# Re-slotting of the one-hot builds in the ScalarE loop of the edge stage

A Trainium2 kernel in raw Bass, reviewed for correctness before it was run.

## The reference

~~~python
import numpy as np
import jax
import jax.numpy as jnp
def _softmax(x, axis=-1):
    return jax.nn.softmax(x, axis=axis)
def _gelu(x):
    return jax.nn.gelu(x, approximate=True)
def _silu(x):
    return jax.nn.silu(x)
def _sigmoid(x):
    return jax.nn.sigmoid(x)
def _layernorm(x, axis=-1, eps=1e-05):
    m = jnp.mean(x, axis=axis, keepdims=True)
    v = jnp.var(x, axis=axis, keepdims=True)
    return (x - m) / jnp.sqrt(v + eps)
def _scatter_add(tgt, idx, src, axis=0):
    return tgt.at[idx].add(src)
def _segment_sum(src, seg, n):
    return jax.ops.segment_sum(src, seg, n)
kernel_name = 'mk_gps_d1_gnn_r32_e1087d'
def setup_inputs(seed: int=0):
    np.random.seed(seed)
    _w = jnp.asarray
    def _rec_inputs():
        import jax
        import jax.numpy as jnp
        _gk = jax.random.key(seed)
        x = -0.0003713 + 1 * jax.random.normal(jax.random.fold_in(_gk, 1), (3125, 256), jnp.float32)
        src = jax.random.randint(jax.random.fold_in(_gk, 2), (50000,), 0, 3125, jnp.int32)
        dst = jax.random.randint(jax.random.fold_in(_gk, 3), (50000,), 0, 3125, jnp.int32)
        _o = jnp.argsort(dst, stable=True)
        src = src[_o]
        dst = dst[_o]
        edge_attr_16 = 0.000398945 + 1.00003 * jax.random.normal(jax.random.fold_in(_gk, 11), (50000, 16), jnp.float32)
        edge_type_3 = jax.random.randint(jax.random.fold_in(_gk, 13), (50000,), 0, 3, jnp.int32)
        node_type_6 = jax.random.randint(jax.random.fold_in(_gk, 14), (3125,), 0, 6, jnp.int32)
        return (x, src, dst, edge_attr_16, edge_type_3, node_type_6)
    x, src, dst, edge_attr_16, edge_type_3, node_type_6 = _rec_inputs()
    def _L0_gnn_setup():
        import jax, jax.numpy as jnp
        import numpy as np
        N, E = (50000, 12500)
        IN_DIM = OUT_DIM = 256
        H, DK = (8, 32)
        NT, ET = (6, 3)
        LN_EPS = 1e-05
        def _type_proj(x, node_types, W, b):
            y_all = jnp.einsum('ni,tio->tno', x, W) + b[:, None, :]
            return y_all[node_types, jnp.arange(x.shape[0])]
        def _forward(node_features, edge_index, node_types, edge_types, Wk, bk, Wq, bq, Wv, bv, relation_pri, Wa, Wm, ln_g, ln_b):
            n = node_features.shape[0]
            K = _type_proj(node_features, node_types, Wk, bk).reshape(n, H, DK)
            Q = _type_proj(node_features, node_types, Wq, bq).reshape(n, H, DK)
            V = _type_proj(node_features, node_types, Wv, bv).reshape(n, H, DK)
            src, tgt = (edge_index[0], edge_index[1])
            Ks, Qt, Vs = (K[src], Q[tgt], V[src])
            inv_sqrt_dk = 1.0 / np.sqrt(DK).astype(np.float32)
            msgs = jnp.zeros((edge_types.shape[0], H, DK), jnp.float32)
            for t in range(ET):
                mask = edge_types == t
                Ke = jnp.einsum('ehd,dk->ehk', Ks, Wa[t])
                Ve = jnp.einsum('ehd,dk->ehk', Vs, Wm[t])
                scores = jnp.sum(Ke * Qt, -1) * inv_sqrt_dk * relation_pri[t]
                scores = jnp.where(mask[:, None], scores, -jnp.inf)
                w = jax.nn.softmax(scores, axis=0)
                msgs = msgs + jnp.where(mask[:, None, None], w[..., None] * Ve, 0.0)
            agg = jax.ops.segment_sum(msgs.reshape(-1, OUT_DIM), tgt, num_segments=n)
            out = agg + node_features
            mu = jnp.mean(out, -1, keepdims=True)
            var = jnp.var(out, -1, keepdims=True)
            return (out - mu) * jax.lax.rsqrt(var + LN_EPS) * ln_g + ln_b
        key = jax.random.key(seed)
        ks = jax.random.split(key, 16)
        glorot = lambda k, shape: jax.random.normal(k, shape, jnp.float32) * np.sqrt(2.0 / (shape[-2] + shape[-1]))
        return {'node_features': jax.random.normal(ks[0], (N, IN_DIM), jnp.float32), 'edge_index': jax.random.randint(ks[1], (2, E), 0, N, jnp.int32), 'edge_features': jax.random.normal(ks[2], (E, 16), jnp.float32), 'node_types': jax.random.randint(ks[3], (N,), 0, NT, jnp.int32), 'edge_types': jax.random.randint(ks[4], (E,), 0, ET, jnp.int32), 'Wk': glorot(ks[5], (NT, IN_DIM, OUT_DIM)), 'bk': jnp.zeros((NT, OUT_DIM), jnp.float32), 'Wq': glorot(ks[6], (NT, IN_DIM, OUT_DIM)), 'bq': jnp.zeros((NT, OUT_DIM), jnp.float32), 'Wv': glorot(ks[7], (NT, IN_DIM, OUT_DIM)), 'bv': jnp.zeros((NT, OUT_DIM), jnp.float32), 'relation_pri': jnp.ones((ET, H), jnp.float32), 'Wa': glorot(ks[8], (ET, DK, DK)), 'Wm': glorot(ks[9], (ET, DK, DK)), 'ln_g': jnp.ones((OUT_DIM,), jnp.float32), 'ln_b': jnp.zeros((OUT_DIM,), jnp.float32)}
    _L0_gnn_all = _L0_gnn_setup()
    _L0_gnn_in = {k: v for k, v in _L0_gnn_all.items() if k in ('Wk', 'bk', 'Wq', 'bq', 'Wv', 'bv', 'relation_pri', 'Wa', 'Wm', 'ln_g', 'ln_b')}
    del _L0_gnn_all
    def _L0_mix_setup():
        import jax, jax.numpy as jnp
        import numpy as np
        N, F, C, H = (32, 128, 256, 8)
        D = C // H
        EPS_ATTN = 1e-06
        EPS_LN = 1e-05
        def layer_norm(x, g, b):
            mu = jnp.mean(x, axis=-1, keepdims=True)
            var = jnp.var(x, axis=-1, keepdims=True)
            return (x - mu) * jax.lax.rsqrt(var + EPS_LN) * g + b
        key = jax.random.key(seed)
        ks = jax.random.split(key, 8)
        s = 1.0 / np.sqrt(C)
        return {'x': jax.random.normal(ks[0], (N, F, C), jnp.float32), 'Wqkv': jax.random.uniform(ks[1], (3 * C, C), jnp.float32, -s, s), 'ln1_g': jnp.ones((C,), jnp.float32), 'ln1_b': jnp.zeros((C,), jnp.float32), 'W1': jax.random.uniform(ks[2], (C, C), jnp.float32, -s, s), 'b1': jax.random.uniform(ks[3], (C,), jnp.float32, -s, s), 'W2': jax.random.uniform(ks[4], (C, C), jnp.float32, -s, s), 'b2': jax.random.uniform(ks[5], (C,), jnp.float32, -s, s), 'ln2_g': jnp.ones((C,), jnp.float32), 'ln2_b': jnp.zeros((C,), jnp.float32)}
    _L0_mix_all = _L0_mix_setup()
    _L0_mix_in = {k: v for k, v in _L0_mix_all.items() if k in ('Wqkv', 'ln1_g', 'ln1_b', 'W1', 'b1', 'W2', 'b2', 'ln2_g', 'ln2_b')}
    del _L0_mix_all
    def _L0_ffn_setup():
        import jax, jax.numpy as jnp
        import numpy as np
        B, S, D = (8, 128, 256)
        H = 4 * D
        CAPACITY = 0.5
        key = jax.random.key(seed)
        ks = jax.random.split(key, 6)
        x = jax.random.normal(ks[0], (B, S, D), dtype=jnp.float32)
        attention_mask = jnp.zeros((B, 1, 1, S), dtype=jnp.float32)
        wr = jax.random.normal(ks[1], (D, 1), dtype=jnp.float32) * 0.02
        br = jnp.zeros((1,), dtype=jnp.float32)
        w1 = jax.random.normal(ks[2], (D, H), dtype=jnp.float32) * 0.02
        b1 = jnp.zeros((H,), dtype=jnp.float32)
        w2 = jax.random.normal(ks[3], (H, D), dtype=jnp.float32) * 0.02
        b2 = jnp.zeros((D,), dtype=jnp.float32)
        return {'x': x, 'attention_mask': attention_mask, 'wr': wr, 'br': br, 'w1': w1, 'b1': b1, 'w2': w2, 'b2': b2}
    _L0_ffn_all = _L0_ffn_setup()
    _L0_ffn_in = {k: v for k, v in _L0_ffn_all.items() if k in ('attention_mask', 'wr', 'br', 'w1', 'b1', 'w2', 'b2')}
    del _L0_ffn_all
    return {'x': x, 'src': src, 'dst': dst, 'edge_attr_16': edge_attr_16, 'edge_type_3': edge_type_3, 'node_type_6': node_type_6, 'L0_gnn_Wk': _L0_gnn_in['Wk'], 'L0_gnn_bk': _L0_gnn_in['bk'], 'L0_gnn_Wq': _L0_gnn_in['Wq'], 'L0_gnn_bq': _L0_gnn_in['bq'], 'L0_gnn_Wv': _L0_gnn_in['Wv'], 'L0_gnn_bv': _L0_gnn_in['bv'], 'L0_gnn_relation_pri': _L0_gnn_in['relation_pri'], 'L0_gnn_Wa': _L0_gnn_in['Wa'], 'L0_gnn_Wm': _L0_gnn_in['Wm'], 'L0_gnn_ln_g': _L0_gnn_in['ln_g'], 'L0_gnn_ln_b': _L0_gnn_in['ln_b'], 'L0_mix_Wqkv': _L0_mix_in['Wqkv'], 'L0_mix_ln1_g': _L0_mix_in['ln1_g'], 'L0_mix_ln1_b': _L0_mix_in['ln1_b'], 'L0_mix_W1': _L0_mix_in['W1'], 'L0_mix_b1': _L0_mix_in['b1'], 'L0_mix_W2': _L0_mix_in['W2'], 'L0_mix_b2': _L0_mix_in['b2'], 'L0_mix_ln2_g': _L0_mix_in['ln2_g'], 'L0_mix_ln2_b': _L0_mix_in['ln2_b'], 'L0_ffn_attention_mask': _L0_ffn_in['attention_mask'], 'L0_ffn_wr': _L0_ffn_in['wr'], 'L0_ffn_br': _L0_ffn_in['br'], 'L0_ffn_w1': _L0_ffn_in['w1'], 'L0_ffn_b1': _L0_ffn_in['b1'], 'L0_ffn_w2': _L0_ffn_in['w2'], 'L0_ffn_b2': _L0_ffn_in['b2']}
def reference(x, src, dst, edge_attr_16, edge_type_3, node_type_6, L0_gnn_Wk, L0_gnn_bk, L0_gnn_Wq, L0_gnn_bq, L0_gnn_Wv, L0_gnn_bv, L0_gnn_relation_pri, L0_gnn_Wa, L0_gnn_Wm, L0_gnn_ln_g, L0_gnn_ln_b, L0_mix_Wqkv, L0_mix_ln1_g, L0_mix_ln1_b, L0_mix_W1, L0_mix_b1, L0_mix_W2, L0_mix_b2, L0_mix_ln2_g, L0_mix_ln2_b, L0_ffn_attention_mask, L0_ffn_wr, L0_ffn_br, L0_ffn_w1, L0_ffn_b1, L0_ffn_w2, L0_ffn_b2):
    import jax
    import jax.numpy as jnp
    def _L0_gnn_ref(node_features, edge_index, edge_features, node_types, edge_types, Wk, bk, Wq, bq, Wv, bv, relation_pri, Wa, Wm, ln_g, ln_b):
        import jax, jax.numpy as jnp
        import numpy as np
        N, E = (50000, 12500)
        IN_DIM = OUT_DIM = 256
        H, DK = (8, 32)
        NT, ET = (6, 3)
        LN_EPS = 1e-05
        def _type_proj(x, node_types, W, b):
            y_all = jnp.einsum('ni,tio->tno', x, W) + b[:, None, :]
            return y_all[node_types, jnp.arange(x.shape[0])]
        def _forward(node_features, edge_index, node_types, edge_types, Wk, bk, Wq, bq, Wv, bv, relation_pri, Wa, Wm, ln_g, ln_b):
            n = node_features.shape[0]
            K = _type_proj(node_features, node_types, Wk, bk).reshape(n, H, DK)
            Q = _type_proj(node_features, node_types, Wq, bq).reshape(n, H, DK)
            V = _type_proj(node_features, node_types, Wv, bv).reshape(n, H, DK)
            src, tgt = (edge_index[0], edge_index[1])
            Ks, Qt, Vs = (K[src], Q[tgt], V[src])
            inv_sqrt_dk = 1.0 / np.sqrt(DK).astype(np.float32)
            msgs = jnp.zeros((edge_types.shape[0], H, DK), jnp.float32)
            for t in range(ET):
                mask = edge_types == t
                Ke = jnp.einsum('ehd,dk->ehk', Ks, Wa[t])
                Ve = jnp.einsum('ehd,dk->ehk', Vs, Wm[t])
                scores = jnp.sum(Ke * Qt, -1) * inv_sqrt_dk * relation_pri[t]
                scores = jnp.where(mask[:, None], scores, -jnp.inf)
                w = jax.nn.softmax(scores, axis=0)
                msgs = msgs + jnp.where(mask[:, None, None], w[..., None] * Ve, 0.0)
            agg = jax.ops.segment_sum(msgs.reshape(-1, OUT_DIM), tgt, num_segments=n)
            out = agg + node_features
            mu = jnp.mean(out, -1, keepdims=True)
            var = jnp.var(out, -1, keepdims=True)
            return (out - mu) * jax.lax.rsqrt(var + LN_EPS) * ln_g + ln_b
        return _forward(node_features, edge_index, node_types, edge_types, Wk, bk, Wq, bq, Wv, bv, relation_pri, Wa, Wm, ln_g, ln_b)
    def _L0_mix_ref(x, Wqkv, ln1_g, ln1_b, W1, b1, W2, b2, ln2_g, ln2_b):
        import jax, jax.numpy as jnp
        import numpy as np
        N, F, C, H = (32, 128, 256, 8)
        D = C // H
        EPS_ATTN = 1e-06
        EPS_LN = 1e-05
        def layer_norm(x, g, b):
            mu = jnp.mean(x, axis=-1, keepdims=True)
            var = jnp.var(x, axis=-1, keepdims=True)
            return (x - mu) * jax.lax.rsqrt(var + EPS_LN) * g + b
        n, f, c = x.shape
        qkv = jnp.einsum('nfc,oc->nfo', x, Wqkv)
        q, k, v = jnp.split(qkv, 3, axis=-1)
        q = q.reshape(n, f, H, D)
        k = k.reshape(n, f, H, D)
        v = v.reshape(n, f, H, D)
        q = jax.nn.elu(q) + 1.0
        k = jax.nn.elu(k) + 1.0
        kv = jnp.einsum('nshd,nshm->nhmd', k, v)
        ksum = jnp.sum(k, axis=1)
        z = 1.0 / (jnp.einsum('nlhd,nhd->nlh', q, ksum) + EPS_ATTN)
        t = jnp.einsum('nlhd,nhmd,nlh->nlhm', q, kv, z)
        t = t.reshape(n, f, c)
        x1 = layer_norm(t + x, ln1_g, ln1_b)
        h = jax.nn.gelu(jnp.einsum('nfc,oc->nfo', x1, W1) + b1, approximate=False)
        y = jnp.einsum('nfc,oc->nfo', h, W2) + b2
        return layer_norm(y + x1, ln2_g, ln2_b)
    def _L0_ffn_ref(x, attention_mask, wr, br, w1, b1, w2, b2):
        import jax, jax.numpy as jnp
        import numpy as np
        B, S, D = (8, 128, 256)
        H = 4 * D
        CAPACITY = 0.5
        b, s, d = x.shape
        weights = (jnp.einsum('bsd,do->bso', x, wr) + br)[..., 0]
        k = max(1, int(CAPACITY * s))
        kk = k - 1 if k > 1 else 1
        _, idx = jax.lax.top_k(weights, k)
        sel_idx = idx[:, :kk]
        sel = jnp.take_along_axis(x, sel_idx[:, :, None], axis=1)
        h = jax.nn.gelu(jnp.einsum('bkd,dh->bkh', sel, w1) + b1)
        y = jnp.einsum('bkh,hd->bkd', h, w2) + b2
        w_sel = jnp.take_along_axis(weights, sel_idx, axis=1)
        y = y * w_sel[..., None]
        batch_idx = jnp.arange(b)[:, None]
        processed = jnp.zeros_like(x).at[batch_idx, sel_idx].set(y)
        return processed + x
    edge_index = jnp.stack([src, dst])
    xn = _layernorm(x, axis=-1)
    x = x + _L0_gnn_ref(xn, edge_index, edge_attr_16, node_type_6, edge_type_3, L0_gnn_Wk, L0_gnn_bk, L0_gnn_Wq, L0_gnn_bq, L0_gnn_Wv, L0_gnn_bv, L0_gnn_relation_pri, L0_gnn_Wa, L0_gnn_Wm, L0_gnn_ln_g, L0_gnn_ln_b) + _L0_mix_ref(xn[None], L0_mix_Wqkv, L0_mix_ln1_g, L0_mix_ln1_b, L0_mix_W1, L0_mix_b1, L0_mix_W2, L0_mix_b2, L0_mix_ln2_g, L0_mix_ln2_b)[0]
    x = x + _L0_ffn_ref(_layernorm(x, axis=-1)[None], L0_ffn_attention_mask, L0_ffn_wr, L0_ffn_br, L0_ffn_w1, L0_ffn_b1, L0_ffn_w2, L0_ffn_b2)[0]
    return x
_drawn_inputs = setup_inputs
def setup_inputs(seed=0):
    import zlib
    import numpy as np
    out = dict(_drawn_inputs(seed))
    spreads = {'L0_gnn_bk': (0.0, 2.0),
     'L0_gnn_bq': (0.0, 2.0),
     'L0_gnn_bv': (0.0, 2.0),
     'L0_gnn_relation_pri': (1.0, 0.6),
     'L0_gnn_ln_g': (1.0, 0.2),
     'L0_gnn_ln_b': (0.0, 0.1),
     'L0_mix_ln1_g': (1.0, 0.2),
     'L0_mix_ln1_b': (0.0, 0.1),
     'L0_mix_ln2_g': (1.0, 0.2),
     'L0_mix_ln2_b': (0.0, 0.1),
     'L0_ffn_b1': (0.0, 0.8),
     'L0_ffn_b2': (0.0, 0.8)}
    factors = {'L0_gnn_Wk': 8.0,
     'L0_gnn_Wq': 8.0,
     'L0_gnn_Wv': 8.0,
     'L0_gnn_Wa': 8.0,
     'L0_gnn_Wm': 8.0,
     'L0_mix_Wqkv': 8.0,
     'L0_mix_b1': 8.0,
     'L0_mix_b2': 4.842,
     'L0_ffn_wr': 7.819,
     'L0_ffn_w1': 8.0,
     'L0_ffn_w2': 8.0}
    for name, (base, spread) in spreads.items():
        noise = np.random.default_rng([zlib.crc32(name.encode()), seed]).standard_normal(out[name].shape)
        drawn = base * np.exp(spread * noise) if base else spread * noise
        out[name] = jnp.asarray(drawn.astype(out[name].dtype))
    for name, factor in factors.items():
        out[name] = (out[name] * factor).astype(out[name].dtype)
    return out
~~~

## The kernel before

This version passed the check below.

Parts that the change does not touch are left out, as marked.

~~~python
from contextlib import ExitStack
import numpy as np
import concourse.bass as bass
import concourse.mybir as mybir
F32 = mybir.dt.float32
I32 = mybir.dt.int32
BF16 = mybir.dt.bfloat16
ALU = mybir.AluOpType
ACT = mybir.ActivationFunctionType
AX = mybir.AxisListType.X
RMAX = bass.bass_isa.ReduceOp.max
ds = bass.ds
P = 128
N, D = 3125, 256
C = D // P
H, DK = 8, 32
NTY, ETY = 6, 3
TH = ETY * H
NT = -(-N // P)
NP = NT * P
LAST = N - (NT - 1) * P
NS = (N + NTY * (P - 1)) // P
E = 50000
EG = 4
BT = 2 * EG
NB = -(-E // (P * BT))
ET = NB * BT
NG = ET // EG
NHG = 2 * NG
RING = 6
QRING = 4
WN = 21
KW = WN * ETY
NPASS = -(-N // (2 * WN))
ERAW = -(-ET // P)
SEG = 5 * 2
NCH = -(-NG // SEG)
F = 4 * D
FJ = F // P
KSEL = max(1, int(0.5 * N)) - 1
EPS_LN, EPS_ATTN = 1e-5, 1e-6
BIG = -3.0e38
EMPTY = -1.0e30
BITS, ROUNDS = 4, 8
def build(nc, a, out):
    def scratch(name, shape, dt=F32):
        return nc.dram_tensor(name, shape, dt, kind="Internal").ap()
# ... lines 48 to 56 left out
    with ExitStack() as ctx:
        def sb(name, shape, dt=F32):
            return ctx.enter_context(nc.sbuf_tensor(name, shape, dt))
# ... lines 60 to 258 left out
        psum = ctx.enter_context(nc.psum_tensor("ps", [P, 8 * 512], F32))
        ps = [psum[:, i * 512:(i + 1) * 512] for i in range(8)]
        stage_sems, stage_no, settled = [], [0], [None]
        def sem(name):
            stage_sems.append(nc.alloc_semaphore(name=f"s{stage_no[0]}_{name}"))
# ... lines 264 to 356 left out
        N_VEC = 2 + 1 + len(vec_names) + 8
# ... lines 358 to 912 left out
                    dve.tensor_tensor(tab_kv[:, ds(t.k, 1), :], ps[1 + t.k][:, :].rearrange("p (a o) -> p a o", a=1),
                                      kv_bias[:, ds(ty, 1), :], ALU.add).then_inc(g_kvc[t.k], 1)
                    seen(dve, g_qp, t.at(-2))
                    seen(dve, g_q, t)
                    settle(dve)
                    dve.tensor_tensor(qT[:, t.k, :].rearrange("p (o n) -> p o n", n=P),
                                      ps[3][:, 0:C * P].rearrange("p (o n) -> p o n", n=P),
                                      q_bias[:, ds(ty, 1), :].rearrange("p a (o n) -> p (a o) n", n=1)
                                      .to_broadcast([P, C, P]), ALU.add).then_inc(g_qc[t.k], 1)
                dve.wait_ge(s_bias, 16 * (2 * NTY + 1))
                flat(NS, kv_out)
                cm = Chain(dve, vmx)
                def shift(t):
                    if t is None:
                        return
                    seen(dve, m_r1, t)
                    seen(dve, m_xh, t.at(-2))
                    dve.scalar_tensor_tensor(nmr[:, t.k:t.k + 1], mvs[:, t.k, 0:1], -1.0, rss[:, t.k, 0:1], ALU.mult, ALU.mult
                                             ).then_inc(m_rs[t.k], 1)
                def elu(t):
                    seen(dve, m_t, t.at(-2))
                    seen(dve, m_exp, t)
                    dve.scalar_tensor_tensor(qf[:, t.k, :], ps[t.k][:, 0:D], 0.0, qexp[:, t.k, :], ALU.max, ALU.add
                                             ).then_inc(m_kf[t.k], 1)
                def attend(t):
                    if t is None:
                        return
                    t3d = ps[2 + t.k][:, 0:C * 132].rearrange("p (c m) -> p c m", c=C)
                    seen(dve, m_t, t)
                    seen(dve, m_xh, t.at(-2))
                    cm(dve.tensor_scalar(den[:, t.k, :].rearrange("p (c h) -> p c h", c=C), t3d[:, :, P:P + 4], EPS_ATTN, None,
                                         ALU.add))
                    cm(dve.reciprocal(den[:, t.k, :], den[:, t.k, :]))
                    cm(dve.tensor_tensor(tx[:, t.k, :].rearrange("p (c h d) -> p c h d", c=C, d=DK),
                                         t3d[:, :, 0:P].rearrange("p c (h d) -> p c h d", d=DK),
                                         den[:, t.k, :].rearrange("p (c h d) -> p c h d", c=C, d=1).to_broadcast([P, C, 4, DK]),
                                         ALU.mult))
                    cm(dve.tensor_tensor(tx[:, t.k, :], tx[:, t.k, :], rows[:, t.t, :], ALU.add))
                    cm(dve.bn_stats(sts[:, t.k, :], tx[:, t.k, :]))
                    dve.bn_aggr(mvs[:, t.k, :], sts[:, t.k, :]).then_inc(m_tx[t.k], 1)
                def residual(t):
                    if t is None:
                        return
                    seen(dve, m_y, t)
                    seen(dve, m_out, t.at(-2))
                    cm(dve.tensor_tensor(x2m[:, t.k, :], ps[6 + t.k][:, 0:D], vecs["L0_mix_b2"][:, :], ALU.add))
                    cm(dve.bn_stats(sts[:, 2 + t.k, :], x2m[:, t.k, :]))
                    dve.bn_aggr(mvs[:, 2 + t.k, :], sts[:, 2 + t.k, :]).then_inc(m_c[t.k], 1)
                def finish(t):
                    if t is None:
                        return
                    seen(dve, m_c, t)
                    cm(dve.scalar_tensor_tensor(x2m[:, t.k, :], x2m[:, t.k, :], mvs[:, 2 + t.k, 0:1], vecs["L0_mix_ln2_g"][:, :],
                                                ALU.subtract, ALU.mult))
                    seen(dve, m_r2, t)
                    seen(dve, m_st, t.at(-2), 16)
                    dve.scalar_tensor_tensor(mo[:, t.k, :], x2m[:, t.k, :], rss[:, 2 + t.k, 0:1], vecs["L0_mix_ln2_b"][:, :],
                                             ALU.mult, ALU.add).then_inc(m_out[t.k], 1)
                def mix(t):
                    shift(t.at(-2))
                    if t.t < NT:
                        elu(t)
                    residual(t.at(-5))
                    attend(t.at(-1))
                    finish(t.at(-6))
                flat(NT, mix, more=6)
        new_stage()
        got = [sem(f"rows_in{k}") for k in range(RING)]
        qin = [sem(f"q_window_in{k}") for k in range(QRING)]
        bc, ab, oh, oc, qd, pr, sc, ms, yd, ye, ud, ue = (sem(n) for n in (
            "keys_spread", "distances", "onehotT", "onehot", "q_rows", "products", "scores", "messages",
            "rows_summed", "rows_kept", "sums_ps", "sums_kept"))
        gp, s_ni, s_im, s_nk = sem("gaps"), sem("slots_counted"), sem("slots_numbered"), sem("keys_negated")
        mk, mxd, mT, mr, mB, sbt, exd, zz, ws = (sem(n) for n in (
            "marked", "maxima", "maxima_turned", "maxima_known", "maxima_spread", "subtracted", "exponentials",
            "totals", "weights"))
        s_ed, s_zk = sem("edge_consts"), sem("totals_kept")
        vd = sem("edge_step")
        fb_a, fb_b, fb_c, fb_d, fb_e, fb_f1, fb_g = (sem(n) for n in (
            "fb_index", "fb_rows", "fb_scores", "fb_v_kept", "fb_maxima", "fb_spread", "fb_totals"))
        fb_h, fb_i, fb_j, fb_k, fb_l, fb_v1, fb_v2, fb_v3 = (sem(n) for n in (
            "fb_v_in", "fb_messages", "fb_sums", "fb_added", "fb_row_index", "fb_step", "fb_step_2", "fb_step_3"))
        fb_n, fb_o, fb_p, fb_f2 = sem("fb_exps"), sem("fb_sum_all"), sem("fb_start"), sem("fb_window_step")
        keys_ps = ps[0][:, 0:2 * P]
        mT_ps = ps[1][0:TH, 0:P]
        mB_ps = ps[1][:, P:P + TH]
        z_ps = ps[1][0:4 * TH, 160:160 + NB]
        sum_ps = ps[2][:, 0:2 * P]
        qr_ps = [psum[:, (4 + 2 * u) * 512:(6 + 2 * u) * 512] for u in range(2)]
        def in_range(g):
            return 0 <= g < NG
        def passes_of(eng):
            return eng.value_load(npass_i[0:1, 0:1], min_val=1, max_val=NPASS)
        with nc.Block() as block:
            @block.sync
            def _(sp):
                def q_window(g):
                    s, u = g % QRING, g // QRING
                    at_least(sp, qd, g - QRING + 1)
                    for hg in range(2):
                        at = sp.value_load(base_q[0:1, 2 * g + hg:2 * g + hg + 1], min_val=0, max_val=ETY * (NP - KW // ETY - 1))
                        sp.dma_start(qwin[64 * hg:64 * hg + 64, s, :], q_rows[ds(at, 64), :]).then_inc(qin[s], 16)
                q_window(0)
                q_window(1)
                for g in range(2, NG):
                    q_window(g)
                n = passes_of(sp)
                with sp.If(n > 1):
                    sp.wait_ge(fb_d, 16 * (NB + 1))
                    sp.wait_ge(fb_p, 1)
                    with sp.Fori(0, NPASS) as r:
                        for hg in range(2):
                            with sp.Fori(0, NB) as b:
                                sp.wait_ge(fb_k, (2 * r + hg) * NB + b + 1)
                                settle(sp)
                                sp.dma_start(fb_v.rearrange("p k d -> p (k d)"),
                                             v_d[ds(b, 1), :, :].rearrange("b p d -> p (b d)")).then_inc(fb_h, 16)
            @block.gpsimd
            def _(pool):
                def rows_of(g):
                    s = g % RING
                    at_least(pool, yd, g - RING + 1)
                    for k in range(EG):
                        e = EG * g + k
                        pool.indirect_dma_start(kv[:, s, k, :], None, kv_d[0:N, :],
                                                bass.IndirectOffsetOnAxis(ap=src_i[:, e:e + 1], axis=0)).then_inc(got[s], 16)
                rows_of(0)
                rows_of(1)
                pool.iota(iota_mi, pattern=[[1, 64]], base=0, channel_multiplier=0).then_inc(s_ni, 1)
                for g in range(2, NG):
                    rows_of(g)
                n = passes_of(pool)
                with pool.If(n > 1):
                    pool.wait_ge(fb_a, 1)
                    pool.iota(base_i[:, :], pattern=[[WN, NHG]], base=0, channel_multiplier=0)
                    pool.iota(fb_acc.bitcast(I32).rearrange("p a b -> p (a b)")[:, 0:KW + 1], pattern=[[1, KW + 1]], base=0,
                              channel_multiplier=0).then_inc(fb_v3, 1)
                    with pool.Fori(0, NB) as b:
                        pool.wait_ge(fb_c, b + 1)
                        pool.wait_ge(fb_d, 16 * (b + 1))
                        settle(pool)
                        pool.tensor_copy(fb_idx, src_i[:, ds(b * BT, BT)]).then_inc(fb_l, 1)
                        pool.tensor_copy(fb_idq, fb_qi[:, ds(b * BT, BT)]).then_inc(fb_l, 1)
                        pool.wait_ge(fb_l, 2 * b + 2)
                        settle(pool)
                        for k in range(BT):
                            pool.indirect_dma_start(kv[:, k // EG, k % EG, :], None, kv_d[0:N, :],
                                                    bass.IndirectOffsetOnAxis(ap=fb_idx[:, k:k + 1], axis=0)
                                                    ).then_inc(fb_b, 16)
                            pool.indirect_dma_start(fb_q[:, k, :], None, q_rows[0:N * ETY, :],
                                                    bass.IndirectOffsetOnAxis(ap=fb_idq[:, k:k + 1], axis=0)
                                                    ).then_inc(fb_b, 16)
            @block.scalar
            def _(act):
                def distances(g):
                    if not in_range(g):
                        return
                    act.wait_ge(bc, g + 1)
                    act.activation(dist, keys_ps, ACT.Abs, bias=iota_n[:, :]).then_inc(ab, 1)
                    at_least(act, qd, g - 1)
                    act.wait_ge(ab, g + 1)
                    act.activation(ohT[:, g % 2, :], dist, ACT.Relu, bias=ones[:, 0:1], scale=-1.0).then_inc(oh, 1)
                def onehots(g):
                    if not in_range(g):
                        return
                    if g == 0:
                        act.wait_ge(s_im, 1)
                        act.wait_ge(s_nk, 1)
                    at_least(act, oc, g)
                    for hg in range(2):
                        for k in range(2):
                            e = EG * g + 2 * hg + k
                            ins = act.activation(gap[:, 2 * k + hg, :], iota_m, ACT.Abs, bias=neg_key[:, e:e + 1])
                    ins.then_inc(gp, 1)
                    at_least(act, yd, g - RING + 1)
                    act.wait_ge(gp, g + 1)
                    act.activation(oneh[:, g % RING, :, :].rearrange("p k m -> p (k m)"), gap.rearrange("p a m -> p (a m)"),
                                   ACT.Relu, bias=ones[:, 0:1], scale=-1.0).then_inc(oc, 1)
                def exponentials(b):
                    if not in_range(2 * b):
                        return
                    act.wait_ge(sbt, b + 1)
                    at_least(act, zz, b - 1)
                    at_least(act, ws, b - 1)
                    act.activation(ex[:, b % 2, :], s3[:, b % 2, 0:BT * TH], ACT.Exp).then_inc(exd, 1)
                def keep_rows(g):
                    if not in_range(g):
                        return
                    act.wait_ge(yd, g + 1)
                    act.activation(ysum, sum_ps, ACT.Copy).then_inc(ye, 1)
                def keep_sums(g):
                    if not in_range(g):
                        return
                    act.wait_ge(ud, g + 1)
                    act.activation(ustore[:, g, :, :].rearrange("p c (g k) -> p c g k", g=2),
                                   sum_ps.rearrange("p (c g k) -> p c g k", c=C, g=2)[:, :, :, 0:KW], ACT.Copy
                                   ).then_inc(ue, 1)
                distances(0)
                for b in range(-1, NB + 3):
                    keep_sums(2 * b - 4)
                    onehots(2 * b + 1)
                    if b >= 0:
                        distances(2 * b + 2)
                    keep_rows(2 * b - 3)
                    exponentials(b - 1)
                    keep_sums(2 * b - 3)
                    onehots(2 * b + 2)
                    distances(2 * b + 3)
                    keep_rows(2 * b - 2)
                act.wait_ge(zz, NB)
                act.activation(zsb[0:4 * TH, :], z_ps, ACT.Copy).then_inc(s_zk, 1)
                n = passes_of(act)
                with act.If(n > 1):
                    act.wait_ge(s_zk, 1)
                    act.sem_inc(fb_d, 16)
                    with act.Fori(0, NB) as b:
                        act.wait_ge(fb_b, 16 * 2 * BT * (b + 1))
                        settle(act)
                        act.dma_start(v_d[ds(b, 1), :, :].rearrange("b p (k d) -> p (b k) d", d=D),
                                      kv[:, 0:2, :, :].rearrange("p s k d -> p (s k) d")[:, :, D:2 * D]).then_inc(fb_d, 16)
                    act.wait_ge(fb_f1, 2)
                    act.activation(fb_s3, fb_s3, ACT.Exp).then_inc(fb_n, 1)
            @block.tensor
            def _(pe):
                def spread_keys(g):
                    if not in_range(g):
                        return
                    at_least(pe, ab, g)
                    for k in range(2):
                        for hg in range(2):
                            e = EG * g + 2 * hg + k
                            ins = pe.matmul(keys_ps[64 * hg:64 * hg + 64, k * P:(k + 1) * P],
                                            keyb[:, e:e + 1].to_broadcast([P, 64]), identb[:, :], start=True, stop=True)
                    ins.then_inc(bc, 1)
                def target_rows(g):
                    if not in_range(g):
                        return
                    s = g % QRING
                    pe.wait_ge(oh, g + 1)
                    pe.wait_ge(qin[s], 32 * (g // QRING + 1))
                    at_least(pe, pr, g - 1)
                    for k in range(2):
                        for hg in range(2):
                            ins = pe.matmul(qr_ps[g % 2][:, (2 * hg + k) * D:(2 * hg + k + 1) * D],
                                            ohT[64 * hg:64 * hg + 64, g % 2, k * P:(k + 1) * P],
                                            qwin[64 * hg:64 * hg + 64, s, :], start=True, stop=True)
                    ins.then_inc(qd, 1)
                def window_sums(g):
                    if not in_range(g):
                        return
                    pe.wait_ge(ms, g + 1)
                    pe.wait_ge(oc, g + 1)
                    at_least(pe, ue, g)
                    s = g % RING
                    for k in range(2):
                        for hg in range(2):
                            ins = pe.matmul(sum_ps[64 * hg:64 * hg + 64, :], oneh[:, s, k, hg * 64:hg * 64 + 64],
                                            kv[:, s, 2 * hg + k, D:2 * D], start=(k == 0), stop=(k == 1))
                    ins.then_inc(yd, 1)
                def turn_sums(g):
                    if not in_range(g):
                        return
                    pe.wait_ge(ye, g + 1)
                    for ch in range(C):
                        ins = pe.transpose(sum_ps[:, ch * P:(ch + 1) * P], ysum[:, ch * P:(ch + 1) * P], ident[:, :])
                    ins.then_inc(ud, 1)
                def totals(b):
                    if not in_range(2 * b):
                        return
                    pe.wait_ge(exd, b + 1)
                    for u in range(2):
                        ins = pe.matmul(z_ps[:, b:b + 1], ex[:, b % 2, u * 4 * TH:(u + 1) * 4 * TH], ones[:, 0:1],
                                        start=(u == 0), stop=(u == 1))
                    ins.then_inc(zz, 1)
                def turn_maxima(b):
                    if not in_range(2 * b):
                        return
                    pe.wait_ge(mxd, b + 1)
                    at_least(pe, mr, b)
                    pe.transpose(ps[1][:, 0:P], mx[:, b % 2, :], ident[:, :]).then_inc(mT, 1)
                def spread_maxima(b):
                    if not in_range(2 * b):
                        return
                    pe.wait_ge(mr, b + 1)
                    at_least(pe, sbt, b)
                    pe.matmul(mB_ps, mall[0:TH, b:b + 1].to_broadcast([TH, P]), ident[0:TH, 0:TH],
                              start=True, stop=True).then_inc(mB, 1)
                pe.wait_ge(s_ed, 1)
                spread_keys(0)
                for b in range(-1, NB + 3):
                    target_rows(2 * b + 1)
                    turn_sums(2 * b - 4)
                    turn_maxima(b - 1)
                    if b >= 0:
                        spread_keys(2 * b + 2)
                    window_sums(2 * b - 3)
                    spread_maxima(b - 1)
                    turn_sums(2 * b - 3)
                    totals(b - 1)
                    spread_keys(2 * b + 3)
                    target_rows(2 * b + 2)
                    window_sums(2 * b - 2)
                n = passes_of(pe)
                with pe.If(n > 1):
                    pe.wait_ge(fb_e, 1)
                    pe.transpose(ps[1][:, 0:P], mx[:, 0, :], ident[:, :]).then_inc(fb_e, 1)
                    pe.wait_ge(fb_e, 3)
                    pe.matmul(mB_ps, fb_mT[0:TH, :].to_broadcast([TH, P]), ident[0:TH, 0:TH],
                              start=True, stop=True).then_inc(fb_f1, 1)
                    pe.wait_ge(fb_g, 1)
                    pe.matmul(ps[1][0:TH, 160:161], fb_m, ones[:, 0:1], start=True, stop=True).then_inc(fb_o, 1)
                    pe.wait_ge(fb_p, 1)
                    with pe.Fori(0, NPASS) as r:
                        for hg in range(2):
                            with pe.Fori(0, NB) as b:
                                pe.wait_ge(fb_i, (2 * r + hg) * NB + b + 1)
                                for ch in range(C):
                                    for k in range(BT):
                                        ins = pe.matmul(sum_ps[:, ch * 64:ch * 64 + 64], fb_v[:, k, ch * P:(ch + 1) * P],
                                                        fb_oh[:, k, :], start=(k == 0), stop=(k == BT - 1))
                                ins.then_inc(fb_j, 1)
            @block.vector
            def _(dve):
                c = Chain(dve, vd)
                def products(g):
                    if not in_range(g):
                        return
                    u = g % RING
                    dve.wait_ge(got[u], 64 * (g // RING + 1))
                    dve.wait_ge(qd, g + 1)
                    k_rows = kv[:, u, :, 0:D]
                    dve.tensor_tensor(k_rows, k_rows, qr_ps[g % 2].rearrange("p (k d) -> p k d", d=D), ALU.mult
                                      ).then_inc(pr, 1)
                def head_sums(g):
                    if not in_range(g):
                        return
                    dve.wait_ge(pr, g + 1)
                    dve.tensor_reduce(scr[:, g // 2 % 2, (g % 2) * EG * H:(g % 2 + 1) * EG * H].rearrange("p (k h) -> p k h", h=H),
                                      kv[:, g % RING, :, 0:D].rearrange("p k (h d) -> p k h d", d=DK), AX, ALU.add
                                      ).then_inc(sc, 1)
                def tiles_by_type(b):
                    return s3[:, b % 2, 0:BT * TH].rearrange("p (k j) -> p k j", j=TH)
                def mark(b):
                    if not in_range(2 * b):
                        return
                    dve.wait_ge(sc, 2 * b + 2)
                    at_least(dve, exd, b - 1)
                    dve.tensor_tensor(s3[:, b % 2, 0:BT * TH].rearrange("p (k t h) -> p k t h", t=ETY, h=H),
                                      scr[:, b % 2, :].rearrange("p (k t h) -> p k t h", t=1, h=H).to_broadcast([P, BT, ETY, H]),
                                      mask3[:, BT * b:BT * (b + 1), :].rearrange("p k (t h) -> p k t h", h=1)
                                      .to_broadcast([P, BT, ETY, H]), ALU.add).then_inc(mk, 1)
                def maxima(b):
                    if not in_range(2 * b):
                        return
                    dve.wait_ge(mk, b + 1)
                    at_least(dve, mT, b - 1)
                    dve.tensor_reduce(mx[:, b % 2, 0:TH], s3[:, b % 2, :].rearrange("p (k j) -> p j k", j=TH), AX, ALU.max
                                      ).then_inc(mxd, 1)
                def maximum(b):
                    if not in_range(2 * b):
                        return
                    dve.wait_ge(mT, b + 1)
                    dve.tensor_reduce(mall[0:TH, b:b + 1], mT_ps, AX, ALU.max).then_inc(mr, 1)
                def subtract(b):
                    if not in_range(2 * b):
                        return
                    dve.wait_ge(mB, b + 1)
                    v = tiles_by_type(b)
                    dve.tensor_tensor(v, v, mB_ps.rearrange("p (k j) -> p k j", k=1).to_broadcast([P, BT, TH]), ALU.subtract
                                      ).then_inc(sbt, 1)
                def weights(b):
                    if not in_range(2 * b):
                        return
                    dve.wait_ge(exd, b + 1)
                    dve.tensor_reduce(wgt[:, b % 2, :].rearrange("p (k h) -> p k h", h=H),
                                      ex[:, b % 2, :].rearrange("p (k t h) -> p k h t", t=ETY, h=H), AX, ALU.add
                                      ).then_inc(ws, 1)
                def messages(g):
                    if not in_range(g):
                        return
                    dve.wait_ge(ws, g // 2 + 1)
                    v = kv[:, g % RING, :, D:2 * D].rearrange("p k (h d) -> p k h d", d=DK)
                    dve.tensor_tensor(v, v, wgt[:, g // 2 % 2, (g % 2) * EG * H:(g % 2 + 1) * EG * H]
                                      .rearrange("p (k h d) -> p k h d", h=H, d=1).to_broadcast([P, EG, H, DK]), ALU.mult
                                      ).then_inc(ms, 1)
                dve.memset(mall[:, :], 0.0)
                dve.memset(s3[:, 0, BT * TH:(BT + 1) * TH], EMPTY)
                dve.memset(s3[:, 1, BT * TH:(BT + 1) * TH], EMPTY)
                c(dve.memset(mx, 0.0))
                dve.sem_inc(s_ed, 1)
                dve.tensor_scalar(neg_key, keyb[:, :], -1.0, None, ALU.mult).then_inc(s_nk, 1)
                dve.wait_ge(s_ni, 1)
                dve.tensor_copy(iota_m, iota_mi).then_inc(s_im, 1)
                for b in range(NB + 2):
                    products(2 * b)
                    maxima(b - 1)
                    head_sums(2 * b)
                    maximum(b - 1)
                    products(2 * b + 1)
                    subtract(b - 1)
                    head_sums(2 * b + 1)
                    weights(b - 1)
                    mark(b)
                    messages(2 * b - 2)
                    messages(2 * b - 1)
                dve.wait_ge(s_zk, 1)
                dve.wait_ge(ue, NG)
                n = passes_of(dve)
                with dve.If(n > 1):
                    c1, c2, cw = Chain(dve, fb_v1), Chain(dve, fb_v2), Chain(dve, fb_f2)
# ... lines 1323 to 1398 left out
        NU = C * NCH
# ... lines 1400 to 1504 left out
        HF = FJ // 2
# ... lines 1506 to 1771 left out
_INS = ["x", "src", "dst", "edge_type_3", "node_type_6", "L0_gnn_Wk", "L0_gnn_Wq", "L0_gnn_bk",
# ... lines 1773 to 1775 left out
def kernel(**inputs):
# ... lines 1777 to 1790 left out
    for name, v in lay.items():
        arrays[f"in_{name}"] = v
        args[name] = nc.dram_tensor(f"in_{name}", v.shape, mybir.dt.from_np(v.dtype), kind="ExternalInput").ap()
    out = nc.dram_tensor("out_0", (N, D), F32, kind="ExternalOutput").ap()
# ... lines 1795 to 1798 left out
~~~

## The change

The edge stage software-pipelines 98 groups of edges over all engines. ScalarE builds two kinds of one-hot there: `distances` for the row lookup and `onehots` for the window sums. The change issues each `onehots` later in the trip, groups 2b and 2b+1 in trip b. The exponentials and PSUM copies that other engines wait for then go first, and each one-hot still lands a trip before `window_sums` reads it.

~~~diff
--- before.py
+++ after.py
@@ -1109,17 +1109,17 @@
                                    ).then_inc(ue, 1)
                 distances(0)
                 for b in range(-1, NB + 3):
                     keep_sums(2 * b - 4)
-                    onehots(2 * b + 1)
                     if b >= 0:
                         distances(2 * b + 2)
                     keep_rows(2 * b - 3)
                     exponentials(b - 1)
+                    onehots(2 * b)
                     keep_sums(2 * b - 3)
-                    onehots(2 * b + 2)
                     distances(2 * b + 3)
                     keep_rows(2 * b - 2)
+                    onehots(2 * b + 1)
                 act.wait_ge(zz, NB)
                 act.activation(zsb[0:4 * TH, :], z_ps, ACT.Copy).then_inc(s_zk, 1)
                 n = passes_of(act)
                 with act.If(n > 1):
~~~

## The check

The check is the build for the chip, then a run in the instruction-level simulator with its race detector on. The run must end, and the outputs must be finite and agree with the reference within bounds. The ways it can end:

A. it passes
B. a data race: two accesses to the same memory (SBUF, PSUM or DRAM) that nothing orders, a PSUM bank conflict among them
C. a semaphore race: a wait that different increments can meet, or an increment or clear that is not ordered with a wait and can change what the wait sees
D. deadlock or hang: instructions wait on each other for ever, whether the build finds the cycle, the simulator stops, or the run times out
E. NaN or inf turns up in an output or on the way
F. wrong values: finite, but they differ from the reference by more than the check allows
G. a read of memory that was never written or still holds another tile's data, or an access out of bounds
H. the build refuses the kernel: no space, an operand or instruction that the hardware rules do not allow, or a check of the builder such as low-precision accumulation
I. the chip stops the program with an error

## The review, before the run

Sizes: NB = 49, NG = 98, RING = 6. The ScalarE loop runs b = -1..51. Only ScalarE's program order changes.

**Coverage and counts.** Trip b now issues `onehots(2 * b)` and `onehots(2 * b + 1)`. Trips 0..48 therefore give groups 0..97, once each and in rising order. `gp` and `oc` still reach 98, and `act.wait_ge(gp, g + 1)` still meets its own increment. The `if g == 0` waits on `s_im` and `s_nk` still come before the first use of `iota_m` and `neg_key`.

**Deadlock.**
- PE's `window_sums(2b-3)` and `window_sums(2b-2)` in trip b need `oc` at 2b-2 and 2b-1. ScalarE issues those one-hots in trips b-2 and b-1.
- `exponentials(b-1)` needs `sbt`, then `mB`, then PE past `window_sums(2b-3)`, which is satisfied.
- `onehots(2b)` needs `yd` at 2b-5, which is older than `keep_rows(2b-3)` in the same trip.
- At startup, `distances(2)` needs `bc` at 3. PE gets there through `target_rows(1)`, which needs `oh` at 2, already issued.
- No cycle was found.

**Buffers whose guards do not move.**
- `oneh`: slot reuse waits for `yd` at g-5, which is `window_sums(g-6)` finished.
- `gap`: `at_least(act, oc, g)` holds the rewrite until the previous Relu has read it.
- `ohT`: `at_least(act, qd, g - 1)`.
- `ex`: `zz` and `ws`.
- `ysum`: `yd`, then `ue`, then `ud`.
- `keys_ps`: PE waits for `ab` before rewriting, and ScalarE waits for `bc` before reading.

**`dist`, the doubtful buffer.** It is single-buffered. `distances(g)` writes it with Abs and reads it with Relu. Nothing in `distances` waits for the Relu of g-1, whose increment is `oh`. The only wait before the Abs is `act.wait_ge(bc, g + 1)`. `spread_keys(g)` itself waits only for `ab` at g, meaning the Abs of g-1.

Two indirect orders covered this before:
- Even g = 2b+2: PE runs `target_rows(2b+1)`, which waits for `oh` at 2b+2, before `spread_keys(2b+2)`. So `bc` implies that the earlier Relu has ended. This is unchanged.
- Odd g = 2b+3: PE runs `spread_keys(2b+3)` before `target_rows(2b+2)`, so the `oh` wait there does not put the Relu of 2b+2 behind `bc`. An order came from ScalarE. `onehots(2b+2)` stood between the two `distances` calls, and its `gp` wait is met by a later ScalarE instruction, so the earlier Relu had ended.

After the change, trips b >= 0 have `onehots(2b)` between `distances(2b+2)` and `distances(2b+3)`, so the `gp` wait survives. Trip b = -1 does not. `distances(0)` is followed by `onehots(-2)`, which returns at `in_range`, and then by `distances(1)`. The previous order had `onehots(0)` there.

The sequence is now Abs0, wait `ab` 1, Relu0 reading `dist`, wait `bc` 2, Abs1 writing `dist`. `bc` reaches 2 once PE has seen `ab` at 1. That can happen while Relu0 is still reading, and nothing waits for `oh` at 1 on that path.

**Whether that counts as a race.** It is a write after a read on one in-order engine, so the values would probably be right. The file nevertheless guards exactly this case elsewhere with waits on the engine's own semaphores. `at_least(act, oc, g)` protects `gap`, and `seen(dve, m_out, t.at(-2))` in `residual` protects `x2m`. Neither wait has another use in the code shown, which suggests that the checker counts same-engine overlap without a semaphore. The Trainium skill's VectorE page likewise says that program order on one engine does not replace a semaphore, though its measurement is of read after write.

**Numerics, shapes, build rules.** No operand, dtype or access pattern changes. The values computed are the same.

Least trust: `distances(0)` to `distances(1)` at b = -1, on `dist`. An `at_least(act, oh, g)` before the Abs would close it.

Chances: A 31, B 62, C 1, D 3, E 0.5, F 1, G 1, H 0.3, I 0.2.

Forecast: B

## The result

The version failed with a data race.

~~~text
RaceCondition: Single-core race (core 0)
WRITE(edge) without proper synchronization with prior op READ(edge) which is Activation instruction #422, but this WRITE is only synchronized with Activation instructions through #421.
Prior Instruction I-10655 : ACT Activation wait:S[s2_distances]>=1 out=[dt.float32@edge_set:[[7808, 128], [1, 256]]] in=[dt.float32@edge_set+512:[[7808, 128], [1, 256]], dt.float32@ones_set:[[128, 128], [1, 1]], -1, 0] func=ActivationFunctionType.Relu  update:S[s2_onehotT]++1
Current Instruction I-10657 : ACT Activation wait:S[s2_keys_spread]>=2 out=[dt.float32@edge_set+512:[[7808, 128], [1, 256]]] in=[dt.float32@ps_set:[[4096, 128], [1, 256]], dt.float32@iota_n_set:[[1, 128], [1, 1]], 1, 0] func=ActivationFunctionType.Abs  update:S[s2_distances]++1
~~~

## The repair

A later version passed the same check. Against the failing version:

~~~diff
--- before.py
+++ after.py
@@ -1131,19 +1131,19 @@
                         act.dma_start(v_d[ds(b, 1), :, :].rearrange("b p (k d) -> p (b k) d", d=D),
                                       kv[:, 0:2, :, :].rearrange("p s k d -> p (s k) d")[:, :, D:2 * D]).then_inc(fb_d, 16)
                     act.wait_ge(fb_f1, 2)
                     act.activation(fb_s3, fb_s3, ACT.Exp).then_inc(fb_n, 1)
             @block.tensor
             def _(pe):
                 def spread_keys(g):
                     if not in_range(g):
                         return
-                    at_least(pe, ab, g)
+                    at_least(pe, oh, g)
                     for k in range(2):
                         for hg in range(2):
                             e = EG * g + 2 * hg + k
                             ins = pe.matmul(keys_ps[64 * hg:64 * hg + 64, k * P:(k + 1) * P],
                                             keyb[:, e:e + 1].to_broadcast([P, 64]), identb[:, :], start=True, stop=True)
                     ins.then_inc(bc, 1)
                 def target_rows(g):
                     if not in_range(g):
                         return
~~~

## Why

**The buffer.** `dist` is one buffer, used by every call of `distances(g)` on ScalarE. The Abs writes it and the Relu that follows reads it. The Relu ends with `.then_inc(oh, 1)`. The next Abs waits only on `act.wait_ge(bc, g + 1)`. In the failing version PE raises `bc` after `at_least(pe, ab, g)`, which covers the earlier Abs but not the Relu.

**What ordered it before.** For the steady odd groups, an `onehots` call stood between the two `distances` calls. Its `act.wait_ge(gp, g + 1)` is met by an increment on a later ScalarE instruction, so it also accounts for the earlier Relu. In trip b = -1 the old code ran `onehots(2 * b + 2)`, which is `onehots(0)`, just before `distances(1)`.

**What the change removed.** The new call between them is `onehots(2 * b)`. In trip b = -1 that is `onehots(-2)`, which returns at `if not in_range(g)`. `keep_sums`, `keep_rows` and `exponentials` return there too. Nothing remains between `distances(0)` and `distances(1)`.

The order is then:
1. Abs of g = 0 writes `dist` and raises `ab` to 1.
2. Relu of g = 0 waits for `ab` at 1 and reads `dist`. It will raise `oh` to 1.
3. PE runs `spread_keys(1)`, which needs only `ab` at 1. In its trip b = -1 this comes before `target_rows(0)`, the first PE call to wait for `oh`. `bc` reaches 2.
4. Abs of g = 1 waits for `bc` at 2 and writes `dist`.

**The message.** The prior instruction waits `S[s2_distances]>=1`, reads `edge_set+512` with Relu and updates `s2_onehotT`: the Relu of g = 0. The current one waits `S[s2_keys_spread]>=2` and writes `edge_set+512` with Abs: the Abs of g = 1. The Relu is Activation #422, and the write is ordered only through #421. By the listing, #421 is the Abs of g = 0, which is what `ab` at 1 covers.

**Other trips.**
- Odd groups from trip 0 on still have an in-range `onehots(2 * b)` in between, whenever `distances(2 * b + 3)` is itself in range.
- Even groups are ordered through PE: `target_rows(2 * b + 1)` waits for `oh` at 2b+2 before `spread_keys(2 * b + 2)`. This covers `distances(2)` as well.

By the code, only the start-up pair was exposed. The run reports that pair; it does not test the others separately.

**The repair.** It is one line in `spread_keys`: `at_least(pe, ab, g)` becomes `at_least(pe, oh, g)`. Now `bc` at g+1 implies `oh` at g, so the Relu of g-1 has finished before the Abs of g may write `dist`. This holds for every g and does not depend on where `onehots` stands.

The old protection of `keys_ps` survives. The Relu of g-1 starts only after `act.wait_ge(ab, g + 1)` for its own group, so `oh` at g implies `ab` at g.

No new cycle arises. The Relu of 2b+2 needs `qd` at 2b+1, from `target_rows(2b)`, which PE issues a trip before `spread_keys(2 * b + 3)`.

The repair adds a real semaphore edge, so it cures the missing order. The moved `onehots` calls stay as they were; their new place was harmful only through the lost wait. The later version passed the check.

**Not settled.** Restoring an in-range one-hot before `distances(1)`, or an `at_least(act, oh, g)` before the Abs (not run), should also work.

## On a chip

Harm is unlikely, but nothing shown settles it. The Trainium skill's ScalarE page says that back-to-back ACTIVATEs overlap by about 93 ns, and its PSUM page that ScalarE's queue is strict FIFO; neither measures a write that follows a read of the same bytes on that engine. By the code, the Abs also has to wait for PE's matmuls of `spread_keys(1)` after `ab` reaches 1, which gives the Relu some time but orders nothing.

## The review in hindsight

The review named the buffer, the pair of instructions and the trip. The deciding step was to evaluate the start-up trip apart from the steady state: "Trip b = -1 does not. `distances(0)` is followed by `onehots(-2)`, which returns at `in_range`, and then by `distances(1)`." Before that it had asked what `bc` really implies, and found that the wait in `spread_keys(g)` itself proves the earlier Abs and not the earlier Relu. It had also found that an order for odd groups came from an unrelated `gp` wait.

Its main doubt was whether a write after a read on one engine counts. It inferred from the file's own guards, such as `at_least(act, oc, g)` for `gap`, that it probably does, and the checker confirmed that it does.

The fix it proposed, a wait on `oh` in `distances` before the Abs, was not run. The actual repair puts the wait on `oh` into `spread_keys`.

## What to carry to other kernels

When calls are moved within a software-pipelined loop, list which waits inside each moved call also order the buffers of its neighbours, and check that each such order survives. Evaluate the prologue and epilogue trips by number, because a call that returns at its range test takes its waits with it. A single buffer written and read by separate compute instructions of one engine, as `dist` is here, still needs an explicit drain of that engine between the last read and the next write, or a semaphore path from the last read, or from a later compute instruction of that engine as `gp` gave here, to the next write, to pass this race detector. It is safer to chain that path from the reader's own increment, as the repair does with `oh`, than from one that covers only the earlier writer.
